# A change to a kernel

A Trainium2 kernel in raw Bass. Each change is traced through the code before it is run; then its result is given, and at the end why.

## The inputs

From the reference program:

~~~python
kernel_name = 'mk_xattn_ffn_d1_seqx_r8_2d0b1d'
~~~

The reference program's inputs, by name, type and shape:

~~~text
x: float32 [64, 64, 256]
ctx_2048: float32 [64, 64, 256]
_lenS2: int32 [64]
L0_xattn_w_q: float32 [256, 256]
L0_xattn_b_q: float32 [256]
L0_xattn_w_k: float32 [256, 256]
L0_xattn_b_k: float32 [256]
L0_xattn_w_v: float32 [256, 256]
L0_xattn_b_v: float32 [256]
L0_xattn_w_k_img: float32 [256, 256]
L0_xattn_b_k_img: float32 [256]
L0_xattn_w_v_img: float32 [256, 256]
L0_xattn_b_v_img: float32 [256]
L0_xattn_w_o: float32 [256, 256]
L0_xattn_b_o: float32 [256]
L0_xattn_g_q: float32 [256]
L0_xattn_g_k: float32 [256]
L0_xattn_g_k_img: float32 [256]
L0_ffn_gate_w: float32 [32, 256]
L0_ffn_Rg: float32 [128, 256]
L0_ffn_Ru: float32 [128, 256]
L0_ffn_Rd: float32 [128, 176]
L0_ffn_Ug: float32 [32, 128, 128]
L0_ffn_Cg: float32 [32, 176, 128]
L0_ffn_Uu: float32 [32, 128, 128]
L0_ffn_Cu: float32 [32, 176, 128]
L0_ffn_Ud: float32 [32, 128, 128]
L0_ffn_Cd: float32 [32, 256, 128]
L0_ffn_s_Rg: float32 [128, 256]
L0_ffn_s_Ug: float32 [128, 128]
L0_ffn_s_Cg: float32 [352, 128]
L0_ffn_s_Ru: float32 [128, 256]
L0_ffn_s_Uu: float32 [128, 128]
L0_ffn_s_Cu: float32 [352, 128]
L0_ffn_s_Rd: float32 [128, 352]
L0_ffn_s_Ud: float32 [128, 128]
L0_ffn_s_Cd: float32 [256, 128]
~~~

## The kernel

This version passes the check below. Parts that the changes do not touch are left out, as marked.

~~~python
from contextlib import ExitStack
import numpy as np
import concourse.bass as bass
from concourse import mybir
F32 = mybir.dt.float32
BF16 = mybir.dt.bfloat16
I32 = mybir.dt.int32
U32 = mybir.dt.uint32
ALU = mybir.AluOpType
ACT = mybir.ActivationFunctionType
AX = mybir.AxisListType
P = 128
BATCH, SEQ, DIM = 64, 64, 256
TOKENS = BATCH * SEQ
TILES = TOKENS // P
# ... lines 16 to 22 stand in the diff
HALF = INNER // 2
SHARED = 2 * INNER
SCH = 3
SLAST = SHARED - 2 * P
SPAD = SCH * P
CAP = TOKENS + P
ETILES = (TOKENS * TOPK + EXPERTS * (P - 1)) // P + 1
DUMP = EXPERTS * CAP
FULL = TOKENS * TOPK // P
SPARE = ETILES - FULL
LN_EPS, RMS_EPS = 1e-5, 1e-6
ROW = DIM + 1
RAW = 2 * (RANK + INNER) + RANK + DIM
def live(i, n):
    return not isinstance(i, int) or 0 <= i < n
def past(i, k):
    return not isinstance(i, int) or i >= k
def landed(i, ring, slot, per=16):
    return (i - slot) * (per // ring) + per
# ... lines 42 to 53 left out
def build(nc, a):
    ctx = ExitStack()
    with ctx:
# ... lines 57 to 68 left out
        ident = sb("ident", [P, P])
# ... lines 70 to 73 left out
        headmask = sb("headmask", [P, GH])
# ... lines 75 to 78 left out
        wkv = sb("wkv", [P, CH, 2 * DIM])
        wo = sb("wo", [P, CH, DIM])
        bq = sb("bq", [P, DIM])
        bk = sb("bk", [P, DIM])
# ... lines 83 to 97 left out
        bank03 = ps("bank03", [P, 4, 512])
        bank4, bank5, bank6, bank7 = (ps(f"bank{k}", [P, 512]) for k in range(4, 8))
        loads_first = [(ident, "ident"), (wq, "wq"), (bq, "bq")]
        loads_next = [(wkv, "wkv"), (bk, "bk"), (gq, "gq"), (gk, "gk"), (headmask, "headmask"), (ones, "ones"),
# ... lines 102 to 108 left out
        def entries(engine, part, first, count, top, why):
            src = part[0:1, first:first + count] if isinstance(first, int) else part[0:1, bass.ds(first, count)]
            return nc.values_load_multi_w_load_instructions(
                src, engines=[engine], min_val=0, max_val=top, skip_runtime_bounds_check_because=why)[1]
        with ExitStack() as cx:
# ... lines 114 to 126 left out
            ctxt = asb("ctxt", [P, 2, CH, P])
# ... lines 128 to 133 left out
            qb = asb("qb", [P, 2, DIM])
            kb = asb("kb", [P, 2, DIM])
# ... lines 136 to 138 left out
            v17 = asb("v17", [P, 2, 2, PAIRS, HD + 1])
            v2 = asb("v2", [P, 2, 2, 2, PAIRS, HD + 1])
            qt = asb("qt", [P, 2, CH, P])
            ktm = asb("ktm", [P, 2, 2 * CH, GH, SEQ])
            smax = asb("smax", [P, 2, GROUPS, CH * GH])
            prob = asb("prob", [P, 2, PAIRS, P])
            probt = asb("probt", [P, 2, PAIRS, P])
            rsum = asb("rsum", [P, 2, PAIRS, 2])
# ... lines 147 to 153 left out
            xn2 = asb("xn2", [P, 2, DIM])
            xn2t = asb("xn2t", [P, 2, CH, P])
            rgu = asb("rgu", [P, 2, TOPK, ROW])
            top8 = asb("top8", [P, 2, 8])
            rgl = asb("rgl", [P, 2, DIM + EXPERTS])
            ntop = asb("ntop", [P, 2, 1])
            top8i = asb("top8i", [P, 2, 8], U32)
            topif = asb("topif", [P, 2, TOPK])
            egate = asb("egate", [P, 2, EXPERTS])
            etop = asb("etop", [P, 2, TOPK])
            zsum = asb("zsum", [P, 2, 2])
            wden = asb("wden", [P, 2, 2])
            chosen = asb("chosen", [P, 2, TOPK, EXPERTS])
            member = asb("member", [P, 2, EXPERTS], BF16)
            free = asb("free", [P, EXPERTS])
            rowof = asb("rowof", [P, 2, EXPERTS])
# ... lines 170 to 178 stand in the diff
            c_ps = bank5[:, 448:448 + EXPERTS]
            o_ps = bank5[:, 0:PAIRS * 2 * (HD + 1)].rearrange("p (g r d) -> p g r d", g=PAIRS, r=2)
            x2t_ps = bank6[:, 0:DIM]
            rgl_ps = bank6[:, 0:DIM + EXPERTS]
            xnt_ps = bank7[:, 0:DIM].rearrange("p (c t) -> p c t", c=CH)
            q_ps = bank7[:, 0:DIM]
            up_ps = bank7[:, 0:2 * INNER]
            down_ps = bank6[:, 0:DIM]
            ld_x, ld_ctx, ld_xres, v2_in, st_x1, st_x2t, sc_out = (
                [asem(f"{n}{k}") for k in range(2)]
                for n in ("ld_x", "ld_ctx", "ld_xres", "v2_in", "st_x1", "st_x2t", "sc_out"))
            ld_raw = [asem(f"ld_raw{k}") for k in range(2)]
            down_psum, down_kept, up_psum, up_kept = (asem(n) for n in ("down_psum", "down_kept", "up_psum", "up_kept"))
            st_fill = asem("st_fill")
            rows_done = asem("rows_done")
            ld_first, ld_next, ld_then, ld_shared = (
# ... lines 195 to 201 left out
            xnt_psum, xnt_done, q_psum, kv_psum = (asem(n) for n in ("xnt_psum", "xnt_done", "q_psum", "kv_psum"))
            qb_done, kb_done, v_done, ssq_done, msq_done, rqk_done, kn_done = (
                asem(n) for n in ("qb_done", "kb_done", "v_done", "ssq_done", "msq_done", "rqk_done", "kn_done"))
            qkt_psum, ktm_done, s_psum, smax_done, ssub_done, prob_done = (
                asem(n) for n in ("qkt_psum", "ktm_done", "s_psum", "smax_done", "ssub_done", "prob_done"))
# ... lines 207 to 220 left out
            ctx_t = a["ctxt"].rearrange("p c (t k) -> t p c k", k=P)
# ... lines 222 to 239 left out
            def at_step(s, n):
                return isinstance(s, int) and s == n
            with nc.Block() as block:
                @block.sync
                def _(sp):
                    def constants(loads, done):
                        for tile, name in loads:
                            src = a[name].broadcast_to([P, DIM]) if name in ("bq", "bk", "bo") else a[name]
                            sp.dma_start(tile[:], src).then_inc(done, 16)
                    def body(s, ph):
                        i, b = s, ph % 2
                        if live(i, TILES):
                            if past(i, 2):
                                sp.wait_ge(xn1_done, i - 1)
                            sp.dma_start(xin[:, b, :], at(x_t, i)).then_inc(ld_x[b], 16)
                        if at_step(s, 0):
                            constants(loads_first, ld_first)
                        if live(i, TILES):
                            if past(i, 2):
                                sp.wait_ge(kv_psum, i - 1)
                            src = ctx_t[i] if isinstance(i, int) else \
                                ctx_t[bass.ds(i, 1), :, :, :].rearrange("t p c k -> (t p) c k")
                            sp.dma_start(ctxt[:, b, :, :], src).then_inc(ld_ctx[b], 16)
                        if at_step(s, 0):
                            constants(loads_next, ld_next)
                        i, b = s - 2, ph % 2
                        if live(i, TILES):
                            if past(i, 2):
# ... lines 268 to 274 left out
                        if live(i, TILES):
                            sp.wait_ge(v_done, i + 1)
                            if past(i, 2):
                                sp.wait_ge(o_psum, i - 1)
                            for n in range(2):
                                for r in range(2):
                                    sp.dma_start(v2[SEQ * r:SEQ * (r + 1), b, n, r, :, :],
                                                 v17[SEQ * n:SEQ * (n + 1), b, r, :, :]).then_inc(v2_in[b], 16)
# ... lines 283 to 288 left out
                        if live(e, EXPERTS):
                            if past(e, 2):
                                sp.wait_ge(up_psum, e - 1)
                            sp.dma_start(raw[:, b, :], at(a["raw"], e)).then_inc(ld_raw[b], 16)
                        if at_step(s, 0):
                            constants(loads_then, ld_then)
                        if at_step(s, TILES):
# ... lines 296 to 313 left out
                def _(pe):
# ... lines 315 to 323 left out
                    def p_turn(s, ph, r):
# ... lines 325 to 327 left out
                        if r == 0:
                            pe.wait_ge(prob_done, i + 1)
                            if past(i, 1):
                                pe.wait_ge(x1_done, i)
                        else:
                            pe.wait_ge(pt0_done, i + 1)
                        for k in range(4):
                            blk = 4 * r + k
                            m = nc.tensor.transpose(pt_ps[:, k, :], prob[:, b, blk, :], ident[:, :])
                        m.then_inc(pt_psum, 1)
                    def p_times_v(s, ph):
                        i, b = s - 3, (ph - 3) % 2
                        if not live(i, TILES):
                            return
                        pe.wait_ge(pt1_done, i + 1)
                        if live(s - 6, TILES):
# ... lines 344 to 351 stand in the diff
                                                     v2[:, b, n, :, pair, :], start=True, stop=True)
                        m.then_inc(o_psum, 1)
                    def x_turn(s, ph):
                        i, b = s - 1, (ph - 1) % 2
                        if not live(i, TILES):
                            return
                        pe.wait_ge(xn1_done, i + 1)
                        if live(s - 2, EXPERTS):
                            pe.wait_ge(up_kept, s - 1)
                        for c in range(CH):
                            m = nc.tensor.transpose(xnt_ps[:, c, :], xn1[:, b, c * P:(c + 1) * P], ident[:, :])
                        m.then_inc(xnt_psum, 1)
                    def q_in(s, ph):
                        i, b = s - 1, (ph - 1) % 2
                        if not live(i, TILES):
                            return
                        pe.wait_ge(xnt_done, i + 1)
                        for c in range(CH):
                            m = nc.tensor.matmul(q_ps, xn1t[:, b, c, :], wq[:, c, :], start=(c == 0), stop=(c == CH - 1))
                        m.then_inc(q_psum, 1)
                    def kv_in(s, ph):
                        i, b = s - 1, (ph - 1) % 2
                        if not live(i, TILES):
# ... lines 375 to 386 stand in the diff
                        if not live(i, TILES):
# ... lines 388 to 405 stand in the diff
                            return
# ... lines 407 to 414 stand in the diff
                    def x2_turn(s, ph):
                        i, b = s - 4, ph % 2
                        if not live(i, TILES):
                            return
                        pe.wait_ge(xn2_done, i + 1)
                        if past(i, 1):
                            pe.wait_ge(rgu_done, i)
                        if live(s - 1, EXPERTS):
                            pe.wait_ge(down_kept, s)
                        for c in range(CH):
                            m = nc.tensor.transpose(x2t_ps[:, c * P:(c + 1) * P], xn2[:, b, c * P:(c + 1) * P], ident[:, :])
                        m.then_inc(x2t_psum, 1)
                    def rgu_in(s, ph):
                        i, b = s - 4, ph % 2
                        if not live(i, TILES):
# ... lines 430 to 434 left out
                    def o_turn(s, ph):
# ... lines 436 to 439 left out
                        for c in range(CH):
                            m = nc.tensor.transpose(pt_ps[:, c, :], on[:, b, c * P:(c + 1) * P], ident[:, :])
# ... lines 442 to 450 left out
                    def down_product(s, ph):
                        e, b = s - 1, (ph - 1) % 2
                        if not live(e, EXPERTS):
                            return
                        if live(s - 5, TILES):
                            pe.wait_ge(rgu_done, s - 4)
                        pe.wait_ge(ld_raw[b], landed(e, 2, b))
                        nc.tensor.matmul(down_ps, raw[:, b, o_ud:o_ud + RANK], raw[:, b, o_cd:o_cd + DIM],
                                         start=True, stop=True).then_inc(down_psum, 1)
                    def up_products(s, ph):
                        e, b = s - 1, (ph - 1) % 2
                        if not live(e, EXPERTS):
                            return
                        if live(s - 1, TILES):
                            pe.wait_ge(qb_done, s)
                        nc.tensor.matmul(up_ps[:, 0:INNER], raw[:, b, o_ug:o_ug + RANK],
                                         raw[:, b, o_cg:o_cg + INNER], start=True, stop=True)
                        nc.tensor.matmul(up_ps[:, INNER:2 * INNER], raw[:, b, o_uu:o_uu + RANK],
                                         raw[:, b, o_cu:o_cu + INNER], start=True, stop=True).then_inc(up_psum, 1)
                    def bias_product():
                        pe.wait_ge(set_up, 2 + CH)
                        pe.wait_ge(ld_then, 16 * len(loads_then))
                        for c in range(CH):
                            m = nc.tensor.matmul(bank4[:, 0:DIM], bv_cols[:, c, :], wo[:, c, :],
                                                 start=(c == 0), stop=(c == CH - 1))
                        m.then_inc(bias_psum, 1)
# ... lines 477 to 492 stand in the diff
                        p_times_v(s, ph)
                        rgu_in(s, ph)
                        o_turn(s, ph)
                        up_products(s, ph)
                        rank(s, ph)
                        project(s, ph)
                        if at_step(s, 2):
                            bias_product()
                    run(pe, body)
                    pe.wait_ge(rgu_done, TILES)
                    pe.wait_ge(found_done, 1)
                    for k in range(2):
                        m = nc.tensor.matmul(bank6[0:1, k * P:(k + 1) * P], found[:, k:k + 1],
                                             ident[:, :], start=True, stop=True)
                    m.then_inc(found_psum, 1)
                    pe.wait_ge(ld_shared, 4 * 16)
                    nc.tensor.matmul(bank03[:, 0, 0:SHARED], sraw[:, s_ug:s_ug + RANK], sraw[:, s_cg:s_cg + SHARED],
                                     start=True, stop=True)
                    nc.tensor.matmul(bank03[:, 1, 0:SHARED], sraw[:, s_uu:s_uu + RANK], sraw[:, s_cu:s_cu + SHARED],
                                     start=True, stop=True)
                    nc.tensor.matmul(bank03[:, 2, 0:DIM], sraw[:, s_ud:s_ud + RANK], sraw[:, s_cd:s_cd + DIM],
                                     start=True, stop=True).then_inc(sh_psum, 1)
                @block.scalar
                def _(act):
                    act.wait_ge(preset, 3)
                    def p_keep(s, ph, r, done):
                        i, b = s - 3, (ph - 3) % 2
                        if not live(i, TILES):
                            return
                        act.wait_ge(pt_psum, 2 * i + r + 1)
                        nc.scalar.activation(probt[:, b, 4 * r:4 * r + 4, :], pt_ps, ACT.Copy).then_inc(done, 1)
                    def body(s, ph):
                        if at_step(s, 2):
                            act.wait_ge(set_up, 2 + CH)
                        i, b = s - 1, (ph - 1) % 2
# ... lines 528 to 533 stand in the diff
                        i, b = s - 2, ph % 2
# ... lines 535 to 546 stand in the diff
                        p_keep(s, ph, 1, pt1_done)
                        if live(e, EXPERTS):
                            nc.scalar.activation(col(down_w, e), down_ps, ACT.Copy).then_inc(down_kept, 1)
                        i, b = s - 4, ph % 2
                        if live(i, TILES):
                            act.wait_ge(x2t_psum, i + 1)
                            if past(i, 2):
                                act.wait_ge(st_x2t[b], landed(i, 2, b) - 16)
                            nc.scalar.activation(xn2t[:, b, :, :].rearrange("p c t -> p (c t)"), x2t_ps,
                                                 ACT.Copy).then_inc(x2t_done, 1)
                        i, b = s - 1, (ph - 1) % 2
                        if live(i, TILES):
                            act.wait_ge(qb_done, i + 1)
                            if past(i, 1):
                                act.wait_ge(ssq_done, 2 * i)
                            nc.scalar.activation(squares[:, :], qb[:, b, :], ACT.Square,
                                                 accum_out=ssq[:, b, 0:1]).then_inc(ssq_done, 1)
                            act.wait_ge(kb_done, i + 1)
# ... lines 565 to 576 stand in the diff
                            nc.scalar.activation(egate[:, b, :], rgl[:, b, DIM:DIM + EXPERTS], ACT.Exp, bias=ntop[:, b, :],
                                                 accum_out=zsum[:, b, 0:1]).then_inc(gexp_done, 1)
                            nc.scalar.activation(etop[:, b, :], top8[:, b, 0:TOPK], ACT.Exp, bias=ntop[:, b, :],
                                                 accum_out=zsum[:, b, 1:2]).then_inc(gexp_done, 1)
                            act.wait_ge(rgu_done, i + 1)
                            if past(i, 2):
                                act.wait_ge(sc_out[b], landed(i, 2, b, 64) - 64)
                            nc.scalar.activation(rgu[:, b, :, 0:DIM],
                                                 rgl[:, b, 0:DIM].unsqueeze(1).broadcast_to([P, TOPK, DIM]), ACT.Copy)
                            nc.scalar.activation(rgu[:, b, :, DIM:ROW].rearrange("p k o -> p (k o)"), col(names, i),
                                                 ACT.Copy).then_inc(rows_done, 1)
                        i, b = s - 3, (ph - 3) % 2
                        if live(i, TILES):
                            act.wait_ge(ot_psum, i + 1)
                            nc.scalar.activation(ot[:, b, :, :], pt_ps[:, 0:CH, :], ACT.Copy).then_inc(ot_done, 1)
                        e = s - 1
# ... lines 593 to 595 left out
                        if live(i, TILES):
                            act.wait_ge(rgu_psum, i + 1)
                            if past(i, 2):
                                act.wait_ge(topi_done, i - 1)
                            nc.scalar.activation(rgl[:, b, :], rgl_ps, ACT.Copy).then_inc(rgu_done, 1)
                        if live(e, EXPERTS):
                            nc.scalar.activation(col(up_w, e), up_ps, ACT.Copy).then_inc(up_kept, 1)
                        i, b = s - 2, ph % 2
                        if live(i, TILES):
                            act.wait_ge(ssub_done, i + 1)
                            pb = prob[:, b, :, :].rearrange("p q k -> p (q k)")
# ... lines 607 to 609 left out
                def _(pool):
# ... lines 611 to 618 left out
                    def body(s, ph):
# ... lines 620 to 635 left out
                        if live(i, TILES):
                            if past(i, 2):
                                pool.wait_ge(x1_done, i - 1)
                            if at_step(s, 3):
                                pool.wait_ge(bo_done, 1)
                            pool.wait_ge(ld_xres[b], landed(i, 2, b))
                            nc.gpsimd.tensor_tensor(xrb[:, b, :], xres[:, b, :], bo[:, :], ALU.add).then_inc(xrb_done, 1)
# ... lines 643 to 652 left out
                def _(dve):
                    nc.vector.memset(mhalf[:, :], -0.5).then_inc(preset, 1)
                    nc.vector.memset(v17[:, :, :, :, :], 1.0).then_inc(preset, 1)
                    nc.vector.memset(v2[:, :, :, :, :, :], 0.0).then_inc(preset, 1)
                    def rank_keep(s, ph):
# ... lines 658 to 662 left out
                        nc.vector.tensor_tensor(rowof[:, b, :], r_ps, free[:, :], ALU.add).then_inc(rowof_done, 1)
                        nc.vector.tensor_tensor(free[:, :], c_ps, free[:, :], ALU.add).then_inc(free_done, 1)
                    def slot_rows(s, ph):
# ... lines 666 to 669 left out
                        nc.vector.tensor_tensor(picked[:, b, :, :], chosen[:, b, :, :],
                                                rowof[:, b, :].unsqueeze(1).broadcast_to([P, TOPK, EXPERTS]),
                                                ALU.mult).then_inc(picked_done, 1)
                        dve.wait_ge(picked_done, i + 1)
                        nc.vector.tensor_reduce(slotf[:, b, :], picked[:, b, :, :], AX.X, ALU.add).then_inc(slotf_done, 1)
                        dve.wait_ge(slotf_done, i + 1)
                        if past(i, 2):
                            dve.wait_ge(sc_out[b], landed(i, 2, b, 64) - 64)
                        nc.vector.tensor_copy(sloti[:, b, :], slotf[:, b, :]).then_inc(sloti_done, 1)
                    def norm1_stats(s, ph):
# ... lines 680 to 682 left out
                        dve.wait_ge(ld_x[b], landed(i, 2, b))
                        nc.vector.bn_stats(stats[:, b, :], xin[:, b, :]).then_inc(ln1_st, 1)
                    def norm1_mean(s, ph):
# ... lines 686 to 688 left out
                        q_bias(s, ph)
                        if not live(i, TILES):
                            return
                        nc.vector.bn_aggr(mean1[:, b, :], stats[:, b, :]).then_inc(ln1_mv, 1)
                        dve.wait_ge(ln1_mv, i + 1)
                        nc.vector.tensor_scalar(mean1[:, b, 1:2], mean1[:, b, 1:2], LN_EPS, None, ALU.add)\
                            .then_inc(ln1_ve, 1)
                    def norm1(s, ph):
                        i, b = s, ph % 2
                        if not live(i, TILES):
                            return
                        dve.wait_ge(ln1_rstd, i + 1)
                        nc.vector.tensor_scalar(xn1[:, b, :], xin[:, b, :], mean1[:, b, 0:1], rstd1[:, b, :],
                                                ALU.subtract, ALU.mult).then_inc(xn1_done, 1)
                    def soft_max(s, ph):
                        i, b = s - 2, ph % 2
# ... lines 705 to 723 stand in the diff
                            return
# ... lines 725 to 737 stand in the diff
                            return
                        dve.wait_ge(o_psum, i + 1)
                        nc.vector.reciprocal(rsum[:, b, :, :], o_ps[:, :, :, HD]).then_inc(rsum_done, 1)
                        dve.wait_ge(rsum_done, i + 1)
                        ov = on[:, b, :].rearrange("p (g r d) -> p (g r) d", g=PAIRS, r=2)
                        nc.vector.tensor_tensor(
                            ov, o_ps[:, :, :, 0:HD].rearrange("p g r d -> p (g r) d"),
                            rsum[:, b, :, :].rearrange("p g r -> p (g r)").unsqueeze(2).broadcast_to([P, HEADS, HD]),
                            ALU.mult).then_inc(on_done, 1)
                    def mean_square(s, ph):
                        i, b = s - 1, (ph - 1) % 2
                        if not live(i, TILES):
                            return
                        dve.wait_ge(ssq_done, 2 * i + 2)
                        nc.vector.tensor_scalar(ssq[:, b, :], ssq[:, b, :], 1.0 / DIM, RMS_EPS, ALU.mult, ALU.add)\
                            .then_inc(msq_done, 1)
                    def k_norm(s, ph):
# ... lines 755 to 758 left out
                        nc.vector.tensor_scalar(kb[:, b, :], kb[:, b, :], rqk[:, b, 1:2], None, ALU.mult)\
# ... lines 760 to 771 left out
                    def choose(s, ph):
# ... lines 773 to 781 left out
                        if live(i, TILES):
                            dve.wait_ge(topif_done, i + 1)
                            nc.vector.tensor_tensor(chosen[:, b, :, :],
                                                    eiota[:, :].unsqueeze(1).broadcast_to([P, TOPK, EXPERTS]),
                                                    topif[:, b, :].unsqueeze(2).broadcast_to([P, TOPK, EXPERTS]),
                                                    ALU.is_equal).then_inc(chosen_done, 1)
                        if live(j, TILES):
                            dve.wait_ge(ln2_mv, j + 1)
                            nc.vector.tensor_scalar(mean2[:, d, 1:2], mean2[:, d, 1:2], LN_EPS, None, ALU.add)\
                                .then_inc(ln2_ve, 1)
                        if live(i, TILES):
                            dve.wait_ge(chosen_done, i + 1)
                            nc.vector.tensor_reduce(member[:, b, :], chosen[:, b, :, :].rearrange("p k e -> p e k"),
                                                    AX.X, ALU.max).then_inc(member_done, 1)
                    def gate_weights(s, ph):
# ... lines 797 to 800 left out
                        nc.vector.scalar_tensor_tensor(out=wden[:, b, 0:1], in0=zsum[:, b, 0:1], scalar=1e-20,
                                                       in1=zsum[:, b, 1:2], op0=ALU.mult, op1=ALU.add)\
# ... lines 803 to 807 left out
                    def residual(s, ph):
# ... lines 809 to 813 left out
                        if past(i, 2):
                            dve.wait_ge(st_x1[b], landed(i, 2, b) - 16)
                        nc.vector.tensor_tensor(x1[:, b, :], y_ps, xrb[:, b, :], ALU.add).then_inc(x1_done, 1)
                        dve.wait_ge(x1_done, i + 1)
                        nc.vector.bn_stats(stats2[:, b, :], x1[:, b, :]).then_inc(ln2_st, 1)
                    def norm2(s, ph):
# ... lines 820 to 823 left out
                        nc.vector.tensor_scalar(xn2[:, b, :], x1[:, b, :], mean2[:, b, 0:1], rstd2[:, b, :],
                                                ALU.subtract, ALU.mult).then_inc(xn2_done, 1)
                    def set_up_biases():
# ... lines 827 to 829 left out
                        nc.vector.tensor_scalar(gqk[:, :], gqk[:, :], float(HD) ** -0.5, None, ALU.mult)\
                            .then_inc(set_up, 1)
                        for c in range(CH):
                            nc.vector.tensor_scalar(bv_cols[:, c, :], ones[:, :], bv[:, c:c + 1], None, ALU.mult)\
                                .then_inc(set_up, 1)
                    def body(s, ph):
                        if at_step(s, 1):
                            dve.wait_ge(ld_first, 16 * len(loads_first))
                        if at_step(s, 2):
                            set_up_biases()
                        if at_step(s, 3):
                            dve.wait_ge(ld_then, 16 * len(loads_then))
                            nc.vector.tensor_copy(tri_h[:, :], tri[:, :]).then_inc(halves_done, 1)
                            nc.vector.tensor_copy(ones_h[:, :], ones[:, :]).then_inc(halves_done, 1)
                            nc.vector.tensor_copy(free[:, :], ebase[:, :]).then_inc(free_done, 1)
                            dve.wait_ge(bias_psum, 1)
# ... lines 846 to 852 stand in the diff
                        soft(s, ph)
                        norm1(s, ph)
                        k_norm(s, ph)
                        gate_top(s, ph)
                        if not live(s - 4, TILES):
                            rank_keep(s, ph)
# ... lines 859 to 864 stand in the diff
                    done = [0]
                    def step(ins):
                        ins.then_inc(chain, 1)
                        done[0] += 1
                        dve.wait_ge(chain, done[0])
                    step(nc.vector.memset(table[:, :, :], 0))
                    dve.wait_ge(ld_no, 16)
                    dve.wait_ge(free_done, TILES + 1)
                    step(nc.vector.tensor_tensor(total_f[:, :], free[:, :], ebase[:, :], ALU.subtract))
                    step(nc.vector.tensor_copy(total_i[:, :], total_f[:, :]))
                    step(nc.vector.tensor_scalar(tiles_i[:, :], total_i[:, :], 7, None, ALU.logical_shift_right))
                    step(nc.vector.tensor_copy(tiles_f[:, :], tiles_i[:, :]))
                    step(nc.vector.tensor_tensor_scan(ends[:, :], ones[:, 0:EXPERTS], tiles_f[:, :], 0.0,
                                                      ALU.mult, ALU.add))
                    step(nc.vector.tensor_tensor(over[:, :], ends[:, :], tile_no[:, 0:1].broadcast_to([P, EXPERTS]),
                                                 ALU.is_le))
                    step(nc.vector.tensor_tensor(skipped[:, :], over[:, :], tiles_f[:, :], ALU.mult))
                    step(nc.vector.tensor_reduce(owner[:, :], over[:, :], AX.X, ALU.add))
                    step(nc.vector.tensor_reduce(start[:, :], skipped[:, :], AX.X, ALU.add))
                    step(nc.vector.tensor_tensor(start[:, :], tile_no[:, 0:1], start[:, :], ALU.subtract))
                    step(nc.vector.tensor_scalar(start[:, :], start[:, :], float(P), None, ALU.mult))
                    nc.vector.tensor_scalar(found[:, 0:1], owner[:, :], float(EXPERTS - 1), None, ALU.min)
                    step(nc.vector.scalar_tensor_tensor(out=row[:, :], in0=owner[:, :], scalar=float(CAP),
                                                        in1=start[:, :], op0=ALU.mult, op1=ALU.add))
# ... lines 889 to 892 left out
                    nc.vector.scalar_tensor_tensor(out=table[:, 1, LOOK + FULL:LOOK + ETILES], in0=tiles_f[0:1, :],
                                                   scalar=float(P), in1=ebase[0:1, :], op0=ALU.mult, op1=ALU.add)
# ... lines 895 to 900 left out
                    nc.vector.tensor_copy(sup_w[:, 0, 0:SHARED], bank03[:, 0, 0:SHARED])
                    nc.vector.tensor_copy(sup_w[:, 1, 0:SHARED], bank03[:, 1, 0:SHARED])
                    step(nc.vector.tensor_copy(sdown_w[:, :], bank03[:, 2, 0:DIM]))
        with ExitStack() as cx:
# ... lines 905 to 919 left out
            xgt_ps = bank03[:, 0, 0:2 * P]
            ht_ps = [bank03[0:HALF, 1, 0:2 * P], bank7[0:HALF, 0:2 * P]]
            gu_ps = [bank03[:, 2 + k, 0:2 * INNER] for k in range(2)]
# ... lines 923 to 954 left out
            part = esb("part", [P, 2, 2, DIM])
            acc = esb("acc", [P, 2, 3, DIM])
            rt_ps = bank03[:, 0, 0:2 * P]
            g_ps = bank03[:, 1, 0:SPAD]
            u_ps = bank03[:, 2, 0:SPAD]
            srt_ps = bank03[:, 3, 0:P]
# ... lines 961 to 971 left out
            with nc.Block() as block:
                @block.sync
                def _(sp):
                    first = [None]
                    def expert(s, ph):
                        fill_tail(sp, mybir.EngineType.SP, s, 0)
                        i, b = s, ph % AHEAD
                        if live(i, N):
# ... lines 980 to 983 left out
                            if past(i, AHEAD):
# ... lines 985 to 992 left out
                    def combine(s, ph):
                        i, b = s, ph % DEPTH
                        if live(i, TILES):
                            if past(i, DEPTH):
# ... lines 997 to 1000 left out
                        if live(i, TILES):
                            if past(i, DEPTH):
# ... lines 1003 to 1017 left out
                def _(pe):
                    owners = [None]
                    def expert(s, ph):
# ... lines 1021 to 1028 left out
                        if live(i, N):
                            pe.wait_ge(rdt_done, i + 1)
                            if past(i, 2):
# ... lines 1032 to 1035 left out
                        if live(i, N):
                            pe.wait_ge(ht_done, i + 1)
                            if past(i, 1):
# ... lines 1039 to 1044 left out
                        if live(i, N):
                            pe.wait_ge(h_done, i + 1)
                            for c in range(2):
                                m = nc.tensor.transpose(ht_ps[b][:, c * P:(c + 1) * P],
                                                        h[:, b, c * HALF:(c + 1) * HALF], ident[:, :])
# ... lines 1050 to 1059 left out
                        if live(i, N):
                            b = (ph - TURN) % AHEAD
                            pe.wait_ge(ld_xg[b], landed(i, AHEAD, b))
                            if past(i, 1):
                                pe.wait_ge(xgt_done, i)
                            for c in range(2):
                                m = nc.tensor.transpose(xgt_ps[:, c * P:(c + 1) * P],
                                                        xg[:, b, c * P:(c + 1) * P], ident[:, :])
                            m.then_inc(xgt_psum, 1)
                    run_experts(pe, expert)
                    def combine(s, ph):
                        i, b = s - 4, ph % 2
                        if live(i, TILES):
                            if past(i, 2):
# ... lines 1074 to 1097 left out
                        if live(i, TILES):
                            d = (ph - 1) % DEPTH
                            pe.wait_ge(ld_x2t[d], landed(i, DEPTH, d))
# ... lines 1101 to 1107 left out
                def _(act):
                    def expert(s, ph):
                        i, b = s - RDOWN, (ph - RDOWN) % 2
                        if live(i, N):
                            act.wait_ge(rd_psum, i + 1)
                            nc.scalar.activation(rdt[:, b, :], rd_ps, ACT.Copy).then_inc(rdt_done, 1)
# ... lines 1114 to 1118 left out
                        if live(i, N):
                            act.wait_ge(xgt_psum, i + 1)
                            nc.scalar.activation(xgt[:, b, :, :].rearrange("p c t -> p (c t)"), xgt_ps, ACT.Copy)\
                                .then_inc(xgt_done, 1)
                    run_experts(act, expert)
                    def combine(s, ph):
                        i, b = s - 3, (ph - 3) % 2
                        if live(i, TILES):
                            act.wait_ge(srt_psum, i + 1)
                            nc.scalar.activation(srt[:, b, :], srt_ps, ACT.Copy).then_inc(srt_done, 1)
# ... lines 1129 to 1134 left out
                        if live(i, TILES):
                            act.wait_ge(rt_psum, i + 1)
                            nc.scalar.activation(rt[:, b, :, :].rearrange("p c t -> p (c t)"), rt_ps, ACT.Copy)\
# ... lines 1138 to 1140 left out
                def _(pool):
                    def expert(s, ph):
                        fill_tail(pool, mybir.EngineType.Pool, s, EXPERTS // 2)
                        i, b = s - LAG, (ph - LAG) % RING
                        if live(i, N):
                            if past(i, RING):
# ... lines 1147 to 1154 left out
                    def combine(s, ph):
                        i, b, d = s - 4, ph % 2, ph % DEPTH
                        if live(i, TILES):
                            pool.wait_ge(wts_done, i + 1)
                            pool.wait_ge(ld_got[d], landed(i, DEPTH, d))
                            nc.gpsimd.tensor_tensor(scaled[:, b, :, :], got[:, d, 0:2, :],
                                                    wts[:, d, 0:2].unsqueeze(2).broadcast_to([P, 2, DIM]), ALU.mult)\
                                .then_inc(scaled_done, 1)
                            if past(i, 2):
                                pool.wait_ge(sum_done, 3 * (i - 1))
                            pool.wait_ge(scaled_done, i + 1)
                            nc.gpsimd.tensor_tensor(part[:, b, 0, :], scaled[:, b, 0, :], scaled[:, b, 1, :], ALU.add)\
                                .then_inc(part_done, 1)
                            pool.wait_ge(ld_x1[d], landed(i, DEPTH, d))
                            pool.wait_ge(part_done, 2 * i + 1)
                            nc.gpsimd.tensor_tensor(part[:, b, 1, :], part[:, b, 0, :], xr1[:, d, :], ALU.add)\
# ... lines 1171 to 1173 left out
                def _(dve):
                    def expert(s, ph):
                        i, b = s - DOWN, (ph - DOWN) % 2
                        if live(i, N):
                            o = (ph - DOWN) % RING
                            dve.wait_ge(ye_psum, i + 1)
                            if past(i, RING):
                                dve.wait_ge(st_y[o], landed(i, RING, o) - 16)
# ... lines 1182 to 1195 left out
                        if live(i, N):
                            dve.wait_ge(xgt_psum, i + 1)
                            if past(i, AHEAD):
# ... lines 1199 to 1201 left out
                    def combine(s, ph):
# ... lines 1203 to 1210 left out
                        if live(i, TILES):
                            if past(i, 2):
                                o = (ph - 6) % DEPTH
                                dve.wait_ge(st_out[o], landed(i - 2, DEPTH, o))
                            dve.wait_ge(part_done, 2 * i + 2)
                            dve.wait_ge(sy_psum, i + 1)
                            nc.vector.tensor_tensor(acc[:, b, 0, :], sy_ps[b], part[:, b, 1, :], ALU.add)\
                                .then_inc(sum_done, 1)
                            for k in range(2):
                                dve.wait_ge(sum_done, 3 * i + k + 1)
                                nc.vector.scalar_tensor_tensor(
                                    out=acc[:, b, k + 1, :], in0=got[:, d, 2 + k, :], scalar=wts[:, d, 2 + k:3 + k],
                                    in1=acc[:, b, k, :], op0=ALU.mult, op1=ALU.add).then_inc(sum_done, 1)
# ... lines 1224 to 1228 left out
def kernel(**inputs):
# ... lines 1230 to 1242 left out
    wv = get["xattn_w_v_img"].reshape(PAIRS, 2, HD, DIM).transpose(1, 0, 2, 3).reshape(DIM, DIM)
    t = lambda n: get["ffn_" + n].transpose(0, 2, 1)
    index = np.arange(P)
    arrays = {
        "x": x,
        "ctxt": ctx.T.reshape(CH, P, TOKENS).transpose(1, 0, 2),
        "ident": np.eye(P, dtype=np.float32),
        "tri": (index[:, None] < index[None, :]).astype(np.float32),
        "ones": np.ones((P, P), np.float32),
        "headmask": ((index[:, None] // HD) % GH == np.arange(GH)[None, :]).astype(np.float32),
# ... lines 1253 to 1259 left out
        "wkv": np.concatenate([rows(get["xattn_w_k_img"]), rows(wv)], axis=2),
        "wo": rows(get["xattn_w_o"]),
        "bq": get["xattn_b_q"][None], "bk": get["xattn_b_k_img"][None], "bo": get["xattn_b_o"][None],
# ... lines 1263 to 1280 left out
    return r.results[0]["out"].reshape(BATCH, SEQ, DIM)
~~~

## The check

Each version is built for the chip and then run in the instruction-level simulator with its race detector on. The run must end, and the outputs must be finite and agree with the reference within bounds. A version can fail by a data race, a semaphore race, a deadlock, NaN or inf, wrong values, a read of memory that it has not written, or a refusal by the build. The simulator fills memory that was never written with NaN and refuses most reads of bytes that still belong to an earlier tile. The race detector takes semaphore waits and drains, with what follows from them, as order. Queue order serves between TensorE's matmuls and transposes, except in the row-tile case below; on another engine it does not order a compute instruction's write after an earlier compute instruction's read, whatever the distance. It also counts as data races, when nothing orders them, two engines on one PSUM bank and 32-partition quadrant, reads included; two matmuls from different row tiles of one tiling mode into one bank and quadrant; and two Pool instructions in which different Q7 cores both read or both write the same 16 partitions, the cores being counted from each operand's start partition. A wait on an engine's compute instruction covers its earlier compute instructions. Most reads of SBUF or PSUM bytes last written under another tensor's name are refused, padding included.

## Change 1, to the kernel above

~~~diff
--- before.py
+++ after.py
@@ -16,7 +16,8 @@
 CH = DIM // P
 HEADS, HD = 16, 16
 PAIRS = HEADS // 2
-GROUPS, GH = 2, 4
+GROUPS, GH = 4, 2
+STRIP = P // GROUPS
 EXPERTS, TOPK = 32, 4
 RANK = 128
 INNER = 176
@@ -170,9 +171,11 @@
             picked = asb("picked", [P, 2, TOPK, EXPERTS])
             slotf = asb("slotf", [P, 2, TOPK])
             sloti = asb("sloti", [P, 2, TOPK], I32)
-            s_ps = bank03[:, 0:GROUPS, :]
-            kv_ps = bank03[:, 2, :]
-            qkt_ps = bank03[:, 3, :].rearrange("p (c t) -> p c t", c=2 * CH)
+            s_ps = bank03[:, 0:GROUPS, 0:DIM]
+            k_ps = bank03[:, 0, DIM:2 * DIM]
+            v_ps = bank03[:, 1, DIM:2 * DIM]
+            qt_ps = bank03[:, 2, DIM:2 * DIM].rearrange("p (c t) -> p c t", c=CH)
+            kt_ps = bank03[:, 3, DIM:2 * DIM].rearrange("p (c t) -> p c t", c=CH)
             y_ps = bank4[:, DIM:2 * DIM]
             pt_ps = bank4[:, :].rearrange("p (c t) -> p c t", c=4)
             r_ps = bank5[:, 480:480 + EXPERTS]
@@ -344,8 +347,8 @@
                             pe.wait_ge(free_done, s - 4)
                         pe.wait_ge(v2_in[b], landed(i, 2, b, 64))
                         for blk in range(PAIRS):
-                            group, c, hp = blk // 4, blk // 2 % 2, blk % 2
-                            pair = PAIRS // CH * c + GH // 2 * group + hp
+                            group, c = blk // CH, blk % CH
+                            pair = PAIRS // CH * c + group
                             for n in range(2):
                                 m = nc.tensor.matmul(o_ps[SEQ * n:SEQ * (n + 1), pair, :, :],
                                                      probt[:, b, blk, SEQ * n:SEQ * (n + 1)],
@@ -375,12 +378,13 @@
                             return
                         if at_step(s, 1):
                             pe.wait_ge(ld_next, 16 * len(loads_next))
-                        if past(i, 1):
-                            pe.wait_ge(kb_done, i)
-                            pe.wait_ge(v_done, i)
+                        if past(i, 2):
+                            pe.wait_ge(ssub_done, i - 1)
                         pe.wait_ge(ld_ctx[b], landed(i, 2, b))
-                        for c in range(CH):
-                            m = nc.tensor.matmul(kv_ps, ctxt[:, b, c, :], wkv[:, c, :], start=(c == 0), stop=(c == CH - 1))
+                        for part, k in ((k_ps, 0), (v_ps, DIM)):
+                            for c in range(CH):
+                                m = nc.tensor.matmul(part, ctxt[:, b, c, :], wkv[:, c, k:k + DIM],
+                                                     start=(c == 0), stop=(c == CH - 1))
                         m.then_inc(kv_psum, 1)
                     def qk_turn(s, ph):
                         i, b = s - 2, ph % 2
@@ -388,18 +392,21 @@
                             return
                         pe.wait_ge(qb_done, i + 1)
                         pe.wait_ge(kn_done, i + 1)
+                        if past(i, 1):
+                            pe.wait_ge(ssub_done, i)
                         for c in range(CH):
-                            nc.tensor.transpose(qkt_ps[:, c, :], qb[:, b, c * P:(c + 1) * P], ident[:, :])
+                            nc.tensor.transpose(qt_ps[:, c, :], qb[:, b, c * P:(c + 1) * P], ident[:, :])
                         for c in range(CH):
-                            m = nc.tensor.transpose(qkt_ps[:, CH + c, :], kb[:, b, c * P:(c + 1) * P], ident[:, :])
+                            m = nc.tensor.transpose(kt_ps[:, c, :], kb[:, b, c * P:(c + 1) * P], ident[:, :])
                         m.then_inc(qkt_psum, 1)
                     def scores_ready(s, ph):
                         i = s - 2
                         if not live(i, TILES):
                             return
                         pe.wait_ge(ktm_done, i + 1)
-                        if past(i, 1):
-                            pe.wait_ge(ssub_done, i)
+                        if live(i + 1, TILES):
+                            pe.wait_ge(kb_done, i + 2)
+                            pe.wait_ge(v_done, i + 2)
                     def scores(s, ph):
                         i, b = s - 2, ph % 2
                         if not live(i, TILES):
@@ -407,8 +414,8 @@
                         for c in range(CH):
                             for n in range(2):
                                 for g in range(GROUPS):
-                                    feats = slice(64 * g, 64 * (g + 1))
-                                    m = nc.tensor.matmul(s_ps[SEQ * n:SEQ * (n + 1), g, c * 256:(c + 1) * 256],
+                                    feats = slice(STRIP * g, STRIP * (g + 1))
+                                    m = nc.tensor.matmul(s_ps[SEQ * n:SEQ * (n + 1), g, c * P:(c + 1) * P],
                                                          qt[feats, b, c, SEQ * n:SEQ * (n + 1)],
                                                          ktm[feats, b, 2 * c + n, :, :], start=True, stop=True)
                         m.then_inc(s_psum, 1)
@@ -477,16 +484,16 @@
                     def body(s, ph):
                         if at_step(s, 1):
                             pe.wait_ge(ld_first, 16 * len(loads_first))
+                        x_turn(s, ph)
+                        kv_in(s, ph)
+                        down_product(s, ph)
+                        qk_turn(s, ph)
                         if at_step(s, 3):
                             pe.wait_ge(bo_done, 1)
                             pe.wait_ge(halves_done, 2)
-                        x_turn(s, ph)
-                        down_product(s, ph)
-                        qk_turn(s, ph)
                         p_turn(s, ph, 0)
                         q_in(s, ph)
                         p_turn(s, ph, 1)
-                        kv_in(s, ph)
                         scores_ready(s, ph)
                         x2_turn(s, ph)
                         scores(s, ph)
@@ -528,6 +535,13 @@
                         if live(i, TILES):
                             act.wait_ge(xnt_psum, i + 1)
                             nc.scalar.activation(xn1t[:, b, :, :], xnt_ps, ACT.Copy).then_inc(xnt_done, 1)
+                            act.wait_ge(kv_psum, i + 1)
+                            if past(i, 2):
+                                act.wait_ge(v2_in[b], landed(i, 2, b, 64) - 64)
+                            nc.scalar.activation(
+                                v17[:, b, :, :, 0:HD],
+                                v_ps.rearrange("p (r g d) -> p r g d", r=2, g=PAIRS),
+                                ACT.Copy).then_inc(v_done, 1)
                         e = s - 1
                         if live(e, EXPERTS):
                             act.wait_ge(down_psum, e + 1)
@@ -535,12 +549,12 @@
                         if live(i, TILES):
                             act.wait_ge(qkt_psum, i + 1)
                             for c in range(CH):
-                                nc.scalar.activation(qt[:, b, c, :], qkt_ps[:, c, :], ACT.Copy,
+                                nc.scalar.activation(qt[:, b, c, :], qt_ps[:, c, :], ACT.Copy,
                                                      scale=gqk[:, c:c + 1])
                         p_keep(s, ph, 0, pt0_done)
                         i, b = s - 2, ph % 2
                         if live(i, TILES):
-                            kt = qkt_ps[:, CH:2 * CH, :].rearrange("p c (n k) -> p (c n) k", n=2)
+                            kt = kt_ps.rearrange("p c (n k) -> p (c n) k", n=2)
                             for g in range(GH):
                                 m = nc.scalar.activation(ktm[:, b, :, g, :], kt, ACT.Copy, scale=headmask[:, g:g + 1])
                             m.then_inc(ktm_done, 1)
@@ -565,12 +579,6 @@
                             act.wait_ge(ssq_done, 2 * i + 1)
                             nc.scalar.activation(squares[:, :], kb[:, b, :], ACT.Square,
                                                  accum_out=ssq[:, b, 1:2]).then_inc(ssq_done, 1)
-                            if past(i, 2):
-                                act.wait_ge(v2_in[b], landed(i, 2, b, 64) - 64)
-                            nc.scalar.activation(
-                                v17[:, b, :, :, 0:HD],
-                                kv_ps[:, DIM:2 * DIM].rearrange("p (r g d) -> p r g d", r=2, g=PAIRS),
-                                ACT.Copy).then_inc(v_done, 1)
                         i, b = s - 5, (ph - 5) % 2
                         if live(i, TILES):
                             act.wait_ge(ntop_done, i + 1)
@@ -705,19 +713,18 @@
                         if not live(i, TILES):
                             return
                         dve.wait_ge(s_psum, i + 1)
-                        sv = s_ps.rearrange("p g (h k) -> p (g h) k", k=SEQ)
-                        mv = smax[:, b, :, :].rearrange("p g h -> p (g h)")
-                        nc.vector.tensor_reduce(mv, sv, AX.X, ALU.max).then_inc(smax_done, 1)
+                        nc.vector.tensor_reduce(smax[:, b, :, :], s_ps.rearrange("p g (h k) -> p g h k", k=SEQ),
+                                                AX.X, ALU.max).then_inc(smax_done, 1)
                     def soft(s, ph):
                         i, b = s - 2, ph % 2
                         if not live(i, TILES):
                             return
-                        sv = s_ps.rearrange("p g (h k) -> p (g h) k", k=SEQ)
-                        mv = smax[:, b, :, :].rearrange("p g h -> p (g h)")
                         dve.wait_ge(smax_done, i + 1)
                         nc.vector.tensor_tensor(
-                            prob[:, b, :, :].rearrange("p q (r k) -> p (q r) k", r=2), sv,
-                            mv.unsqueeze(2).broadcast_to([P, HEADS, SEQ]), ALU.subtract).then_inc(ssub_done, 1)
+                            prob[:, b, :, :].rearrange("p (g c) (r k) -> p g (c r) k", c=CH, r=2),
+                            s_ps.rearrange("p g (h k) -> p g h k", k=SEQ),
+                            smax[:, b, :, :].unsqueeze(3).broadcast_to([P, GROUPS, CH * GH, SEQ]),
+                            ALU.subtract).then_inc(ssub_done, 1)
                     def q_bias(s, ph):
                         i, b = s - 1, (ph - 1) % 2
                         if not live(i, TILES):
@@ -725,13 +732,13 @@
                         dve.wait_ge(q_psum, i + 1)
                         nc.vector.tensor_tensor(qb[:, b, :], q_ps, bq[:, :], ALU.add).then_inc(qb_done, 1)
                     def k_bias(s, ph):
-                        i, b = s - 1, (ph - 1) % 2
-                        if not live(i, TILES):
-                            return
-                        if at_step(s, 1):
+                        i, b = s, ph % 2
+                        if not live(i, TILES):
+                            return
+                        if at_step(s, 0):
                             dve.wait_ge(ld_next, 16 * len(loads_next))
                         dve.wait_ge(kv_psum, i + 1)
-                        nc.vector.tensor_tensor(kb[:, b, :], kv_ps[:, 0:DIM], bk[:, :], ALU.add).then_inc(kb_done, 1)
+                        nc.vector.tensor_tensor(kb[:, b, :], k_ps, bk[:, :], ALU.add).then_inc(kb_done, 1)
                     def o_norm(s, ph):
                         i, b = s - 3, (ph - 3) % 2
                         if not live(i, TILES):
@@ -846,7 +853,6 @@
                             nc.vector.tensor_tensor(bo[:, :], bank4[:, 0:DIM], bo[:, :], ALU.add).then_inc(bo_done, 1)
                         norm1_stats(s, ph)
                         norm1_mean(s, ph)
-                        k_bias(s, ph)
                         soft_max(s, ph)
                         mean_square(s, ph)
                         o_norm(s, ph)
@@ -859,6 +865,7 @@
                         residual(s, ph)
                         choose(s, ph)
                         gate_weights(s, ph)
+                        k_bias(s, ph)
                         norm2(s, ph)
                         slot_rows(s, ph)
                     run(dve, body)
~~~

### Trace

1. Hunks in order:
 - GROUPS, GH = 4, 2 and STRIP = 32.
 - PSUM views: `s_ps` is banks 0-3, columns 0:256. `k_ps`, `v_ps`, `qt_ps`, `kt_ps` take columns 256:512 of banks 0, 1, 2, 3.
 - `p_times_v`: new blk-to-pair map.
 - `kv_in`: waits on `ssub_done`, two groups in banks 0 and 1.
 - `qk_turn`: new `ssub_done` wait, banks 2 and 3. `scores_ready`: waits on `kb_done`, `v_done`.
 - `scores`: 32-row strips, 128 columns per matmul.
 - PE body: `kv_in` moves early, the step 3 waits move later.
 - ACT: the v17 copy moves early; qt and kt read new views.
 - DVE: 4-D softmax views; `k_bias` now serves tile s, late in the body.

2. Head mapping. Feature c*128 + 32g + 16r is head 8c + 2g + r, so pair = 4c + g. `scores` puts it in `s_ps[..., g, c*128 + 64r + k]`. `soft` writes prob block (g c), so blk = 2g + c, with (r k) inside. `p_times_v` takes group = blk // 2, c = blk % 2, pair = 4c + group. blk 0 gives pair 0, blk 3 gives 5, blk 7 gives 7. `headmask` is `(index // 16) % 2 == r`, and its shape follows GH. `ktm` is [P,2,4,2,64], so its operand has N = 128, equal to the output slice. The values agree.

3. Operand shapes. `s_ps` as p g h k is [128,4,4,64] with g stride 512, so g cannot merge with h; as written the view has three free dims. The prob output merges (c r) at stride 64. `smax` is [P,4,4] per buffer, broadcast on the last dim. The reduce output is [P,4,4]. The Trainium skill's DVE page on scalar operands names three 3-D patterns for tensor_tensor; three free dims fit if the partition is counted apart, which is also how the v17 copy on ACT is shaped. The input is fp32 and only one input is in PSUM.

4. Do score strips collide? Row tiles start at partitions 0, 32, 64, 96, and strip g writes only bank g. Within a bank the row tile stays the same for all c and n. The PSUM page of the Trainium skill forbids different row tiles in one bank and quadrant; here each strip has its own bank. The full-height `kv_in` and transposes share those banks in another tiling mode and at other columns. K = 32 with M = 64 at starts 0 and 64 has legal start partitions. No accumulation is open across a `start=True`: k's two matmuls end before v's, and both end before `scores`.

5. Bank conflicts in a middle step, s = 10. `kv_in` (tile 9) waits `ssub_done` >= 8, so tile 7, whose scores were issued at step 9, has been read. Its previous k and v (tile 8) were read before step 9's `scores_ready`, which waited `kb_done` and `v_done` >= 9. `qk_turn` (tile 8) waits `ssub_done` >= 8, clearing DVE reads of banks 2 and 3. `scores` (tile 8) waits `ktm_done` 9, which covers ACT's qt and kt reads, and `kb_done`, `v_done` >= 10. DVE reads bank 0 while ACT reads bank 1, so those two do not meet.

6. First trips. Step 1 writes k and v of tile 0 with no earlier user. At step 2, `kv_in` has i = 1 and neither an ssub nor a kb wait. Can it overwrite tile 0's k and v? `x_turn` at step 2 waits `xn1_done` >= 2; that is norm1 of DVE step 1, queued after `k_bias` of step 0, and a wait on an engine's compute instruction covers its earlier compute instructions. For v, `live(0, EXPERTS)` gives `up_kept` >= 1, queued on ACT after the tile 0 v17 copy. Both reads are ordered. Step 3 has i = 2 and waits `ssub_done` >= 1, tile 0.

7. Last trips. At s = 32, `kv_in` handles tile 31 and `scores` tile 30 waits for 32 on both semaphores. At s = 33, i + 1 = 32 is not live, and step 32 already waited for those reads. DVE's `k_bias` of tile 31 falls at its step 31, the range norm1 already uses, so dynamic steps hold it.

8. Does DVE's look-ahead deadlock? `k_bias` at DVE step s waits `kv_psum` >= s+1, from PE step s+1. That needs `xn1_done` s+1 (norm1 earlier in DVE step s), `ssub_done` s-1 (soft, earlier in step s), `up_kept` s from ACT step s, and all of PE step s. Only `norm2` and `slot_rows` of step s lie behind `k_bias`. PE step s has `x2_turn` on tile s-4.

9. The index of `norm2` is left out, but printed order bounds it. Before the change `o_norm` at DVE step s waited for `p_times_v` at PE step s, which follows `x2_turn` of tile s-4. Since `norm2` follows `o_norm`, that passing order needs tile s-4 finished at DVE step s-1. So PE step s does not need this step's `norm2`. `slot_rows` feeds only the scatter; ACT's `sc_out` wait is for a tile two back. Pool's full order is left out, and no printed line shows it closing a cycle.

10. ACT and PE. The early v17 copy at ACT step s waits `kv_psum` >= s, reached near the top of PE step s after `up_kept` s-1 from ACT step s-1. ACT's `kb_done` >= s comes from DVE step s-1. At step 3, had `bo_done` come before `kv_in`, DVE step 2 would wait on itself; the diff puts it after `qk_turn`, still before the first `p_turn`, which writes bank4. `halves_done` remains ahead of `rank`. `bias_product` at step 2 needs `set_up`, from the head of DVE step 2.

11. Buffer reuse. `kb[b]` is written for tile s while tile s-2 may be transposed at PE step s: the wait `kv_psum` >= s+1 covers that earlier `qk_turn`. ACT's square of tile s-2 is covered by `ssq_done` in `mean_square`. v17 keeps its `v2_in` wait and the preset wait. `smax` reuse is ordered by `s_psum`, behind `ssub_done`. `bk` is awaited at step 0, and SP issues `loads_next` in step 0 with no DVE dependency.

12. Weighing: no fault follows from the printed lines. The riskiest new access is `kv_in` of tile 1 over tile 0's k and v, closed by `xn1_done` 2 and `up_kept` 1 in `x_turn`. Residual doubt lies in the left-out Pool order and the 32-row by 64-column tile form. The forecast is a pass.

Verdict before the run: it passes the check (chance of passing: 80 in 100).

### Result

The version passed the check. It also gave the right result on a Trainium2 chip.

## Why change 1 passed

A near version deadlocked:

~~~text
DeadlockException: Deadlock detected!
simulate(): machine quiescent with 14 timeline(s) still parked — deadlock:
  Core 0: PE waits for DVE, DVE waits for PE.
  The program has branches, so an instruction said to be still to come may never run.
  Core 0: PE is stuck at I-384 (EventSemaphore, just before kernel.py:365): bo_done (Sem128) is 0 and must be >= 1. DVE I-2117 (TensorTensor, kernel.py:853) would add 1, but comes 4 instructions after I-2111, where DVE is stuck.
  Core 0: DVE is stuck at I-2111 (TensorTensor, kernel.py:741): kv_psum (Sem140) is 2 and must be >= 3. PE I-
~~~

From that version to this one:

~~~diff
--- before.py
+++ after.py
@@ -485,11 +485,11 @@
                         if at_step(s, 1):
                             pe.wait_ge(ld_first, 16 * len(loads_first))
-                        if at_step(s, 3):
-                            pe.wait_ge(bo_done, 1)
-                            pe.wait_ge(halves_done, 2)
                         x_turn(s, ph)
                         kv_in(s, ph)
                         down_product(s, ph)
                         qk_turn(s, ph)
+                        if at_step(s, 3):
+                            pe.wait_ge(bo_done, 1)
+                            pe.wait_ge(halves_done, 2)
                         p_turn(s, ph, 0)
                         q_in(s, ph)
~~~

Moving `k_bias` to tile s makes DVE end step 2 by waiting for `kv_psum` >= 3. Only `kv_in` in PE step 3 adds that third increment. DVE adds `bo_done` at the head of its own step 3, so PE must issue that `kv_in` before it waits for `bo_done`.

The near version put `pe.wait_ge(bo_done, 1)` ahead of `x_turn` and `kv_in`. Its message shows the cycle: PE is stuck with `bo_done` 0, needing 1. DVE is stuck at I-2111 with `kv_psum` 2, needing 3. I-2117, which would add to `bo_done`, lies behind I-2111.

Here the wait stands after `qk_turn`. For tiles 2 and 1, the DVE signals that `x_turn`, `kv_in` and `qk_turn` await at step 3 are `xn1_done` 3, `ssub_done` 1, `qb_done` 2 and `kn_done` 2. The printed calls put their producers ahead of `k_bias` in DVE step 2; the increment of `kn_done` itself is left out.

The wait still precedes `p_turn(s, ph, 0)`, whose `pt_ps` writes bank4 while the `bo` addition must already have read `bank4[:, 0:DIM]`. It also keeps `halves_done` ahead of `rank`. The deciding rule comes from the code and the message: a queue halted at a wait issues nothing behind it.

The trace in hindsight. The forecast was right. Step 10 decided it: with `bo_done` before `kv_in`, "DVE step 2 would wait on itself", which is the deadlock of the near version. Step 8 supplied the look-ahead count, `kv_psum` >= s+1 from PE step s+1, which the message confirms at s = 2. Step 9 inferred the place of `norm2` from printed order, because its index is left out, and left Pool's order open. Step 3 rested partly on a likeness to the v17 copy, and step 12 doubted the 32-row by 64-column tile. The simulator pass settles Pool's order for the check; the correct chip run settles that the softmax operand and the tile form work there.

To carry over. When a consumer is moved one tile ahead so that it waits for a product of the producer's next step, list every wait the producer meets before that product, one-time startup waits included, and check that none needs something the consumer issues after its own wait.
